# A change to a kernel

A Trainium2 kernel in raw Bass. Each change is traced through the code before it is run; then its result is given, and at the end why.

## The inputs

The reference program's inputs, by name, type and shape:

~~~text
x: float32 [4, 512, 128]
ctx_1024: float32 [4, 32, 128]
L0_xattn_wq: float32 [128, 128]
L0_xattn_bq: float32 [128]
L0_xattn_wk: float32 [128, 128]
L0_xattn_bk: float32 [128]
L0_xattn_wv: float32 [128, 128]
L0_xattn_bv: float32 [128]
L0_xattn_wo: float32 [128, 128]
L0_xattn_bo: float32 [128]
L0_ffn_Wr: float32 [128, 8]
L0_ffn_br: float32 [8]
L0_ffn_W_up: float32 [4, 128, 341]
L0_ffn_b_up: float32 [4, 341]
L0_ffn_W_down: float32 [8, 341, 128]
L0_ffn_b_down: float32 [8, 128]
L1_xattn_Wq: float32 [128, 128]
L1_xattn_Wkv: float32 [256, 128]
L1_xattn_Wout: float32 [128, 128]
L1_ffn_W1: float32 [8, 512, 128]
L1_ffn_b1: float32 [8, 512]
L1_ffn_W2: float32 [8, 128, 512]
L1_ffn_b2: float32 [8, 128]
~~~

## The kernel

This version passes the check below. Parts that the changes do not touch are left out, as marked.

~~~python
from contextlib import ExitStack
import numpy as np
import concourse.bass as bass
from concourse import mybir
B, SEQ, D = 4, 512, 128
KV = 32
P = 128
N_TOK = B * SEQ
TILES = N_TOK // P
TPB = SEQ // P
HEADS = (16, 8)
EXPERTS, GROUPS = 8, 4
CAP = N_TOK // EXPERTS
HALVES = CAP // P
# ... lines 15 to 26 left out
ROW = D + EXPERTS
SLOT_B = 16
BELOW = (SLOT_B - 1) / 2
ROUND = 1.5 * 2.0 ** 27
EPS = 1e-5
WARM0 = 6, 4
KEEP_RAMP = 8
Y_BUFFERS = 3
SPARSE = EXPERTS - 2
DENSE_GROUP = SPARSE // 2
# ... lines 37 to 43 stand in the diff
I16, I32, U32 = mybir.dt.int16, mybir.dt.int32, mybir.dt.uint32
ALU = mybir.AluOpType
ACT = mybir.ActivationFunctionType
X_AXIS = mybir.AxisListType.X
def columns(**widths):
    at, out = 0, {}
    for name, width in widths.items():
# ... lines 51 to 60 stand in the diff
    def __init__(self, engine, semaphore):
        self.engine, self.semaphore, self.count = engine, semaphore, 0
    def step(self, instruction):
        instruction.then_inc(self.semaphore, 1)
        self.count += 1
    def settle(self):
        self.engine.wait_ge(self.semaphore, self.count)
def build(nc, ins, out):
    with ExitStack() as ctx:
        def sb(name, shape, dt=F32):
            return ctx.enter_context(nc.sbuf_tensor(name, shape, dt))
        def sem(name):
            return ctx.enter_context(nc.semaphore(name))
        bank = [ctx.enter_context(nc.psum_tensor(f"bank{i}", [P, 512], F32)) for i in range(8)]
        TX = bank[0]
        ring = bank[1:4]
        score_bank = bank[4:6]
        ctx_bank, sum_bank = bank[6], bank[7]
# ... lines 79 to 82 left out
        dense_ring = bank[0], bank[1], bank[6], bank[7]
        dense_bank = (bank[3], bank[4], bank[0], bank[1]), (bank[7], bank[2], bank[0], bank[1])
        dispatch = nc.dram_tensor("dispatch_rows", [N_TOK, ROW], F32).ap()
        y = [nc.dram_tensor(f"y{i}", [N_TOK, D], F32).ap() for i in range(Y_BUFFERS)]
        c32 = sb("c32", [P, C32_W])
        csm = sb("csm", [P, CSM_W], F16)
        ident_bf = sb("ident_bf", [P, P], BF16)
        c16 = sb("c16", [P, C16_W], F16)
        kbits = sb("kbits", [P, STEPS * 8], I32)
        csum = sb("csum", [P, CSUM_W])
        def k32(name):
            return c32[:, C32[name][0]:C32[name][1]]
# ... lines 95 to 98 left out
        def k16(name):
            return c16[:, C16[name][0]:C16[name][1]]
# ... lines 101 to 103 left out
        rope = [sb(f"rope{a}", [P, 2, SEQ]) for a in range(2)]
# ... lines 105 to 135 left out
        q_ab = sb("q_ab", [P, 2, SEQ])
        q_a, q_b = q_ab[:, 0, :], q_ab[:, 1, :]
        q_t = [sb(f"q_t{i}", [P, SEQ]) for i in range(2)]
        q_tr = [sb(f"q_tr{i}", [P, SEQ], F32R) for i in range(2)]
        m_max = sb("m_max", [P, TPB, 16])
        m_hl = [sb(f"m_hl{i}", [P, TPB, 32], BF16) for i in range(2)]
        m_t = [sb(f"m_t{i}", [P, SEQ], BF16) for i in range(2)]
        probs_all = sb("probs", [P, 4, SEQ])
        probs = [probs_all[:, i, :] for i in range(4)]
        recip = sb("recip", [P, SEQ])
        recip_few = sb("recip_few", [P, P])
        att_t = [sb(f"att_t{i}", [P, SEQ]) for i in range(2)]
# ... lines 148 to 150 left out
        l_sum = sb("l_sum", [P, TILES])
        weight = sb("weight", [P, TILES, EXPERTS])
        cand = sb("cand", [P, EXPERTS, 8], I32)
        hit = [sb(f"hit{i}", [P, EXPERTS, 8]) for i in range(2)]
        above = sb("above", [P, CANDS, TILES, EXPERTS], BF16)
        picks = sb("picks", [P, 2, TILES + 1, EXPERTS], BF16)
# ... lines 157 to 163 stand in the diff
            "p (i k e) -> p i e k", i=2, e=EXPERTS)
        cand_hi = halves(cand[:, :, :], I16)[:, 0, :, :]
        hit_hi = [halves(hit[1][:, :, :], BF16)[:, i, :, :] for i in range(2)]
# ... lines 167 to 175 stand in the diff
        mid_last = (q_t[0], q_t[1], att_t[0], att_t[1])
        mid_one = sb("mid_one", [P, TILES, P])
        dense_gate = sb("dense_gate", [P, TILES, EXPERTS - SPARSE])
        def mid(b, f):
            if f == FT - 1:
                return mid_last[b][:, :]
# ... lines 182 to 186 left out
        y_back = (xn[:, :, :], probs_all[:, :, :].rearrange("p a n -> p (a n)").rearrange("p (t d) -> p t d", d=D))
# ... lines 188 to 191 left out
        expert_out = xn_t[:, :, :].rearrange("p (e h) d -> p e h d", h=HALVES)
        zero = sb("zero", [P, D])
        table_probe = sb("table_probe", [P, 8])
        load = {n: sem(f"load_{n}") for n in (
            "x0", "x1", "x2", "x3", "c32", "c32_first", "csm", "late", "kbits", "w_att0", "att1", "b_row",
# ... lines 197 to 206 left out
        class Attention:
            def __init__(self, a):
# ... lines 209 to 213 left out
                self.scale = float(D // self.heads) ** -0.5
# ... lines 215 to 240 left out
                self.out_psum = sem(f"out_psum_{a}")
                self.resid_done = sem(f"resid_done_{a}")
        att = [Attention(0), Attention(1)]
        bo_added = sem("bo_added")
        ident_ready = sem("ident_ready")
        router_psum, logit_ready, l_exp_ready = sem("router_psum"), sem("logit_ready"), sem("l_exp_ready")
# ... lines 247 to 253 stand in the diff
        gathered = [sem(f"gathered{i}") for i in range(SPARSE)]
        dense_up_psum, dense_mid, mid_ones = sem("dense_up_psum"), sem("dense_mid"), sem("mid_ones")
        dense_psum, dense_added = sem("dense_psum"), sem("dense_added")
        rows_psum, rows_t_ready = sem("rows_psum"), sem("rows_t_ready")
        up_psum, hidden_ready = sem("up_psum"), sem("hidden_ready")
        down_psum, expert_ready = sem("down_psum"), sem("expert_ready")
# ... lines 260 to 271 left out
        def counted_parts(s):
            cut = TILES // 2 if s < UPPER_STEPS else FIRST_WIDE
            return slice(0, cut), slice(cut, TILES)
        def tok(ap):
            return ap.rearrange("(p t) d -> p t d", t=TILES)
        def wait_tokens_early(engine, n, b, j=TPB - 1):
# ... lines 278 to 282 left out
        def wait_tokens_late(engine, n, b, j=TPB - 1):
# ... lines 284 to 289 left out
        def _(sp):
            def get(dst, src, name):
                sp.dma_start(dst, src).then_inc(load[name], 16)
# ... lines 293 to 298 left out
            get(c32[:, FIRST_W:C32_W], ins["c32"][:, FIRST_W:C32_W], "c32")
# ... lines 300 to 302 left out
            get(b_row[:, :], ins["b_row"][None, :].to_broadcast([P, D]), "b_row")
# ... lines 304 to 311 left out
            get(b2b[:, :, :], ins["b2"][None, :, :].to_broadcast([P, GEMMS, D]), "late")
            get(c16[:, :], ins["c16"], "late")
# ... lines 314 to 317 left out
            for i in range(Y_BUFFERS):
                sp.dma_start(tok(y[i]), zero[:, None, :].to_broadcast([P, TILES, D])).then_inc(y_init, 16)
            for b in range(B):
                span = slice(TPB * b, TPB * (b + 1))
                wait_tokens_late(sp, 1, b)
                sp.dma_start(tok(dispatch)[:, span, 0:D], xn[:, span, :]).then_inc(dispatched[0], 16)
            sp.wait_ge(weight_ready, 1)
            sp.dma_start(tok(dispatch)[:, :, D:ROW], weight[:, :, :]).then_inc(dispatched[1], 16)
            def wait_added(i):
                sp.wait_ge(added[i], 16 * HALVES * Y_OF.count(i))
            wait_added(0)
            sp.dma_start(y_back[0], tok(y[0])).then_inc(y_whole, 16)
            sp.wait_ge(expert_ready, HALVES * SPARSE)
# ... lines 331 to 335 left out
            sp.wait_ge(up_psum, SPARSE)
# ... lines 337 to 347 left out
        def pe_transpose_context(pe, L):
            pe.wait_ge(load["ctx"], 16)
            pe.wait_ge(load["c32_first"], 16)
            nc.tensor.transpose(score_bank[0][:, 0:P], ctx_rows[:, :], k32("ident")).then_inc(L.ctx_psum, 1)
        def pe_project_keys(pe, L):
            W = w_att[L.a]
            pe.wait_ge(load["w_att0" if L.a == 0 else "att1"], 16 * (1 + L.a))
# ... lines 355 to 363 left out
                    last = nc.tensor.matmul(L.v_bank[:, b * P:(b + 1) * P], k32("ones"), k32("bv"),
                                            start=False, stop=True)
            last.then_inc(L.v_psum, 1)
        def dve_rotate_keys(dve, chain, L):
# ... lines 368 to 371 left out
            dve.wait_ge(load["rope0" if L.a == 0 else "att1"], 32)
# ... lines 373 to 381 left out
        def dve_first_keys(dve, L):
            dve.wait_ge(load["c32_first"], 16)
            dve.wait_ge(L.k_rot_ready, 1)
            spread_keys(nc.vector, L, 0).then_inc(L.k_bd_dve, 1)
        def dve_values(dve, L):
            dve.wait_ge(load["c32"], 16)
# ... lines 388 to 390 left out
            nc.vector.tensor_tensor(v_bd[:, :, :], vp, mask, ALU.mult).then_inc(L.v_bd_ready, 1)
# ... lines 392 to 402 left out
                last = nc.tensor.transpose(dst[:, j * P:(j + 1) * P], xn[:, TPB * b + j, :], k32("ident"))
# ... lines 404 to 426 left out
        def pe_max_scores(pe, L, b, i):
            width = L.heads * KV
            per = 512 // width
            dst = pe_fill(pe, L, use_max(L, b) + i)
# ... lines 431 to 461 left out
        def pe_spread(pe, L, b):
            dst = last_sum if b == B - 1 else sum_bank
# ... lines 464 to 468 left out
        def act_spread(act, L, b):
# ... lines 470 to 472 left out
            nc.scalar.activation(recip[:, :], (last_sum if b == B - 1 else sum_bank)[:, :],
                                 ACT.Copy).then_inc(L.spread_ready, 1)
        def pe_values(pe, L, b):
# ... lines 476 to 478 left out
            for summing in (False, True):
                if summing:
                    dst = last_sum if last_batch else sum_bank
                    if 1 <= b < B - 1:
                        pe.wait_ge(L.resid_done, b)
                else:
                    dst = last_ctx if last_batch else ctx_bank
                    if 1 <= b < B - 1:
                        pe.wait_ge(L.att_ready, b)
                if summing:
                    pe.wait_ge(load["csum"], 16)
# ... lines 490 to 511 left out
                nc.tensor.matmul(dst[:, :], ksm("ones"), ksm("neg0"), start=True, stop=True)
        def pe_attention(pe, L, n, aside, ramp=None):
# ... lines 514 to 534 left out
            pe.wait_ge(load["csm"], 16)
# ... lines 536 to 589 left out
        def act_tokens(act, n, b, src):
            act.wait_ge(xn_psum[n], b + 1)
            nc.scalar.activation(xn_t[:, TPB * b:TPB * (b + 1), :].rearrange("p j t -> p (j t)"), src[:, :],
                                 ACT.Copy).then_inc(xn_t_ready[n], 1)
        def act_attention(act, L, n, ramp=None):
            def tokens(b):
                act_tokens(act, n, b, sum_bank if b == 1 else TX)
            def rounded_q(b):
                act.wait_ge(L.q_ready, b + 1)
                nc.scalar.activation(q_tr[b % 2][:, :], q_t[b % 2][:, :], ACT.Copy).then_inc(L.qr_ready, 1)
# ... lines 600 to 612 left out
            for b in range(B):
                rows_m = 2 * L.heads
                act.wait_ge(L.m_psum, b + 1)
                nc.scalar.activation(m_t[b % 2][0:rows_m, :], TX[:, :].bitcast(BF16)[0:rows_m, 0:SEQ],
                                     ACT.Copy).then_inc(L.m_t_ready, 1)
# ... lines 618 to 621 left out
                for g in range(L.hg):
# ... lines 623 to 626 left out
                    nc.scalar.activation(probs[v % 4][:, :], score_bank[v % 2][:, :], ACT.Exp,
                                         scale=L.scale).then_inc(L.probs_ready, 1)
# ... lines 629 to 643 left out
        def dve_attention(dve, chain, L, n, resid, early):
            cos, sin = rope[L.a][:, 0, :], rope[L.a][:, 1, :]
            def query(b):
# ... lines 647 to 649 left out
                for i, (dst, table) in enumerate(((q_a, cos), (q_b, sin))):
# ... lines 651 to 655 left out
                    if L.a == 0:
                        nc.vector.scalar_tensor_tensor(dst[:, :], src[:, :], b_col[:, i:i + 1], table,
                                                       ALU.add, ALU.mult).then_inc(read, 1)
                    else:
                        nc.vector.tensor_tensor(dst[:, :], src[:, :], table, ALU.mult).then_inc(read, 1)
# ... lines 661 to 680 left out
            def scale(b):
                dve.wait_ge(L.spread_ready, b + 1)
                nc.vector.tensor_tensor(att_t[b % 2][:, :], (last_ctx if b == B - 1 else ctx_bank)[:, :], recip[:, :],
                                        ALU.mult).then_inc(L.att_ready, 1)
# ... lines 685 to 726 left out
        def act_rough(act, n, b):
# ... lines 728 to 731 left out
            nc.scalar.activation(rstd[:, span], ln_s[:, span], ACT.Exp, scale=-0.5).then_inc(rough_ready, 1)
        def dve_refine(dve, chain, n, b, batches=1):
# ... lines 734 to 742 left out
            chain.step(nc.vector.scalar_tensor_tensor(r, a, 1.5, r, ALU.add, ALU.mult))
            chain.settle()
        def dve_normalise(x, n, t):
            nc.vector.tensor_scalar(xn[:, t, :], x[:, t, :], moments[:, t, 0:1], rstd[:, t:t + 1],
                                    ALU.subtract, ALU.mult).then_inc(xn_dve[n], 1)
        def pool_refine(pool, chain, n, b):
            ops = nc.gpsimd
            span = slice(TPB * b, TPB * (b + 1))
            r, a, v = rstd[:, span], ln_a[:, span], ln_v[:, span]
            pool.wait_ge(moments_ready[n], b + 1)
            chain.step(ops.tensor_scalar(v, moments[:, span, 1], EPS, -0.5, ALU.add, ALU.mult))
            pool.wait_ge(rough_ready, rough_count(n, b))
            chain.step(ops.tensor_tensor(a, r, r, ALU.mult))
            chain.settle()
            chain.step(ops.tensor_tensor(a, a, v, ALU.mult))
            chain.settle()
            chain.step(ops.tensor_scalar(a, a, 1.5, None, ALU.add))
            chain.settle()
            chain.step(ops.tensor_tensor(r, r, a, ALU.mult))
            chain.settle()
        def pool_centre(x, span):
            return nc.gpsimd.tensor_tensor(xn[:, span, :], x[:, span, :],
                                           moments[:, span, 0:1].to_broadcast([P, TPB, D]), ALU.subtract)
        def pool_normalise(pool, chain, x, n, b):
# ... lines 767 to 769 left out
            span = slice(TPB * b, TPB * (b + 1))
            chain.step(pool_centre(x, span))
            chain.settle()
            nc.gpsimd.tensor_tensor(xn[:, span, :], xn[:, span, :], rstd[:, span][:, :, None].to_broadcast([P, TPB, D]),
                                    ALU.mult).then_inc(xn_pool[n], 1)
        @block.gpsimd
        def _(pool):
# ... lines 777 to 782 left out
            for i in range(2):
                chain.settle()
                chain.step(P_.memset(hidden[i][BIAS_ROW:P, FT - 1, :], 1.0))
            chain.settle()
# ... lines 787 to 794 left out
            pool.wait_ge(load["c32_first"], 16)
# ... lines 796 to 801 left out
            pool.wait_ge(load["b_row"], 16)
            for b in range(B):
                P_.tensor_tensor(x_add[:, TPB * b:TPB * (b + 1), :], x_in[:, TPB * b:TPB * (b + 1), :],
                                 b_row[:, None, :].to_broadcast([P, TPB, D]), ALU.add).then_inc(bo_added, 1)
# ... lines 806 to 811 left out
            pool.wait_ge(att[1].k_bd_pool, 1 + B)
            for b in range(B):
                if b >= 1:
                    pool.wait_ge(mid_ones, b)
                P_.memset(mid(b, FT - 1)[BIAS_ROW:P, :], 1.0).then_inc(mid_ones, 1)
            def gather(e):
# ... lines 818 to 824 stand in the diff
                        rows[:, h * SPARSE + e, :], None, dispatch,
                        bass.IndirectOffsetOnAxis(ap=slot_token[:, c:c + 1].bitcast(U32), axis=0)).then_inc(gathered[e], 16)
            def add(e):
                pool.wait_ge(expert_ready, HALVES * (e + 1))
                earlier = Y_OF[:e].count(Y_OF[e])
                first = earlier == 0
                if first:
                    pool.wait_ge(y_init, 16 * Y_BUFFERS)
                else:
                    pool.wait_ge(added[Y_OF[e]], 16 * HALVES * earlier)
                for h in range(HALVES):
                    c = h * EXPERTS + e
                    P_.indirect_dma_start(
                        y[Y_OF[e]],
                        bass.IndirectOffsetOnAxis(ap=slot_token[:, c:c + 1].bitcast(U32), axis=0),
                        expert_out[:, e, h, :], None,
                        compute_op=ALU.bypass if first else ALU.add).then_inc(added[Y_OF[e]], 16)
            pool.wait_ge(mid_ones, B)
            for e in range(SPARSE):
                gather(e)
            for e in range(SPARSE):
                add(e)
            pool.wait_ge(xn_dve[2], 2 * TPB)
            for b in range(2, B):
                span = slice(TPB * b, TPB * (b + 1))
# ... lines 850 to 853 left out
            def add_bias(b):
                P_.tensor_tensor(x_add[:, TPB * b:TPB * (b + 1), :].rearrange("p (g t) d -> p g t d", t=TPG),
                                 x_mid[:, TPB * b:TPB * (b + 1), :].rearrange("p (g t) d -> p g t d", t=TPG),
                                 c21[:, 2 * b:2 * b + 2, :][:, :, None, :].to_broadcast([P, 2, TPG, D]),
                                 ALU.add).then_inc(x3c_ready, 1)
            def final(b):
                span = slice(TPB * b, TPB * (b + 1))
# ... lines 861 to 864 left out
            for half in range(2):
                chain.step(P_.tensor_tensor(c21[:, 4 * half:4 * half + 4, :], c21[:, 4 * half:4 * half + 4, :],
                                            b2b[:, 4 * half:4 * half + 4, :], ALU.add))
            chain.settle()
# ... lines 869 to 873 left out
            pool_centre(x_mid, slice(TPB * (B - 2), TPB * (B - 1))).then_inc(xn_pool[3], 1)
# ... lines 875 to 880 left out
        def _(act):
            def get(dst, src, name):
                act.dma_start(dst, src).then_inc(load[name], 16)
# ... lines 884 to 887 left out
            get(c32[:, 0:FIRST_W], ins["c32"][:, 0:FIRST_W], "c32_first")
# ... lines 889 to 895 left out
            nc.scalar.activation(
                ctx_t[:, :, :, :],
                score_bank[0][:, 0:P].rearrange("p (b k) -> p b k", b=B)[:, :, None, :].to_broadcast([P, B, 4, KV]),
                ACT.Copy).then_inc(att[0].ctx_t_ready, 1)
            act_tokens(act, 0, 0, TX)
            act_rough(act, 0, 1)
            nc.scalar.activation(ident_bf[:, :], k32("ident"), ACT.Copy).then_inc(ident_ready, 1)
            act_attention(act, att[0], 0)
            def combined(g):
                act.wait_ge(w21_psum, g + 1)
                nc.scalar.activation(w21[:, g, :], w21_bank[g % 2][:, 0:D], ACT.Copy).then_inc(w21_ready, 1)
# ... lines 907 to 913 left out
            load_table(ACT.Silu)
            act.wait_ge(att[0].out_psum, B)
            for u in range(DENSE_UPS):
                b, f = u // FT, u % FT
                n = P if f < FT - 1 else F_LAST
# ... lines 919 to 932 stand in the diff
                    act.wait_ge(up_psum, e - 1)
                nc.scalar.activation(rows_t[e % 2][:, :], bank[e % 2][:, 0:CAP], ACT.Copy).then_inc(rows_t_ready, 1)
            copy_rows(0)
            for e in range(SPARSE):
                if e + 1 < SPARSE:
# ... lines 938 to 941 left out
                pair = bank[2 + 2 * (e % 2)], bank[3 + 2 * (e % 2)]
# ... lines 943 to 948 left out
            for g in range(GEMMS):
                half = g // 4
                nc.scalar.activation(c_one[half][:, g % 4, :], bank[4][:, half * D:(half + 1) * D], ACT.Copy,
                                     scale=k32("crow")[:, g:g + 1]).then_inc(c_one_ready, 1)
            combined(WHILE_LN)
            act_rough(act, 2, 0)
            def ramp(step):
                if step == 0:
                    act.wait_ge(w21_psum, GEMMS)
                    nc.scalar.activation(w21[:, WHILE_LN + 1:GEMMS, :].rearrange("p g d -> p (g d)"), bank[5][:, :],
                                         ACT.Copy).then_inc(w21_ready, 1)
                else:
                    half = step - 1
                    act.wait_ge(cb_psum, half + 1)
                    nc.scalar.activation(c21[:, 4 * half:4 * half + 4, :].rearrange("p g d -> p (g d)"),
                                         (ring[2], ctx_bank)[half][:, :], ACT.Copy).then_inc(c21_copied, 1)
            act_attention(act, att[1], 2, ramp)
            for b in range(2):
                act.wait_ge(fin_psum, b + 1)
                nc.scalar.activation(xn[:, TPB * b:TPB * (b + 1), :].rearrange("p j d -> p (j d)"), fin_bank[b][:, :],
                                     ACT.Copy).then_inc(fin_copied, 1)
# ... lines 970 to 974 left out
        def _(dve):
            chain = Chain(dve, dve_step)
            V = nc.vector
            dve.wait_ge(load["x0"], 16)
# ... lines 979 to 982 left out
            dve.wait_ge(load["x1"], 16)
            dve_moments(chain, 0, x_in, 1)
            dve_rotate_keys(dve, chain, att[0])
            def early0(step):
# ... lines 987 to 990 left out
                else:
                    dve.wait_ge(load[f"x{step}"], 16)
# ... lines 993 to 998 left out
            lp = bank[5][:, 0:TILES * EXPERTS].rearrange("p (t e) -> p t e", t=TILES)
            chain.step(V.tensor_reduce(l_max[:, :], lp, X_AXIS, ALU.max))
            chain.settle()
            V.tensor_tensor(logit[:, :, :], lp, l_max[:, :, None].to_broadcast([P, TILES, EXPERTS]),
                            ALU.subtract).then_inc(logit_ready, 1)
            dve.wait_ge(l_exp_ready, 1)
            chain.step(V.tensor_reduce(l_sum[:, :], l_exp[:, :, :], X_AXIS, ALU.add))
            chain.settle()
            chain.step(V.reciprocal(l_sum[:, :], l_sum[:, :]))
            chain.settle()
            V.tensor_tensor(weight[:, :, :], l_exp[:, :, :], l_sum[:, :, None].to_broadcast([P, TILES, EXPERTS]),
                            ALU.mult).then_inc(weight_ready, 1)
            dve.wait_ge(weight_ready, 1)
            dve.wait_ge(load["kbits"], 16)
            chain.step(V.tensor_copy(weight_hi[:, :, :], weight[:, :, :].bitcast(BF16)[:, :, 1:2 * EXPERTS:2]))
            between = {1: lambda: dve_values(dve, att[1])}
            for s in range(STEPS):
# ... lines 1016 to 1020 left out
                step_bits = (kbits[:, s * 8:(s + 1) * 8].bitcast(I16)[:, 1:16:2] if upper else
                             kbits[:, s * 8:(s + 1) * 8])[:, :, None].to_broadcast([P, 8, EXPERTS])
                tried_k = tried.rearrange("p e k -> p k e")
                if s == 0:
                    chain.step(V.tensor_copy(tried_k, step_bits))
                    chain.step(V.memset(base, 0.0))
                else:
                    chain.step(V.tensor_tensor(tried_k, base.bitcast(bits_type).rearrange("p e o -> p o e")
                                               .to_broadcast([P, 8, EXPERTS]), step_bits, ALU.bitwise_or))
                chain.settle()
                cf = tried_k[:, 1:8, :].bitcast(value_type)
                for part in counted_parts(s):
                    n = part.stop - part.start
                    V.tensor_tensor(above[:, :, part, :],
                                    tokens[:, None, part, :].to_broadcast([P, CANDS, n, EXPERTS]),
                                    cf[:, :, None, :].to_broadcast([P, CANDS, n, EXPERTS]),
# ... lines 1037 to 1040 left out
                cnt = bank[2][:, 0:CANDS * EXPERTS].rearrange("p (k e) -> p k e", k=CANDS)
                chain.step(V.scalar_tensor_tensor(found[s % 2].rearrange("p e k -> p k e")[:, 1:8, :], cnt, float(CAP), cf,
                                                  ALU.is_ge, ALU.mult))
                chain.settle()
                chain.step(V.tensor_reduce(after[(s + 1) % 2][:, :, 0:1], found[s % 2][:, :, :], X_AXIS, ALU.max))
                chain.settle()
            limit = hit_w[STEPS % 2][:, :, 0:1].rearrange("p e o -> p o e").to_broadcast([P, TILES, EXPERTS])
            V.tensor_tensor(picks[:, 0, 0:TILES, :], weight[:, :, :], limit, ALU.is_gt).then_inc(picks_ready, 1)
            V.tensor_tensor(picks[:, 1, 0:TILES, :], weight[:, :, :], limit, ALU.is_equal).then_inc(picks_ready, 1)
            dve.wait_ge(picks_ready, 2)
            chain.step(V.tensor_scalar(pos_far[:, :, :, :], picks[:, :, 0:TILES, :], -4096.0, 4096.0 - BELOW, ALU.mult, ALU.add))
            chain.settle()
            dve.wait_ge(prefix_ready, 1)
            pre = bank[5][:, 0:2 * (TILES + 1) * EXPERTS].rearrange("p (k t e) -> p k t e", k=2, t=TILES + 1)
            chain.step(V.tensor_tensor(pos_k[:, :, :, :], pre[:, :, 0:TILES, :], pos_far[:, :, :, :], ALU.add))
            chain.settle()
            chain.step(V.tensor_tensor(pos_k[:, 1, :, :], pos_k[:, 1, :, :],
                                       pre[:, 0, TILES:TILES + 1, :].to_broadcast([P, TILES, EXPERTS]), ALU.add))
            chain.settle()
            chain.step(V.tensor_tensor(pos_a[:, :, :], pos_k[:, 0, :, :], pos_k[:, 1, :, :], ALU.min))
            chain.settle()
            chain.step(V.tensor_scalar(pos_h[:, 0, :, :], pos_a[:, :, :], ROUND, ROUND, ALU.add, ALU.subtract))
# ... lines 1063 to 1090 stand in the diff
                    t = TPB * b + j
                    V.scalar_tensor_tensor(x_in[:, t, :], dense_bank[i][b][:, j * D:(j + 1) * D], dense_gate[:, t, i:i + 1],
                                           base[:, t, :], ALU.mult, ALU.add).then_inc(dense_added, 1)
            def scale_rows(e):
                dve.wait_ge(down_psum, e + 1)
                for h in range(HALVES):
                    V.tensor_scalar(expert_out[:, e, h, :], bank[6 + e % 2][:, h * D:(h + 1) * D],
                                    rows[:, h * SPARSE + e, D + e:D + e + 1], None, ALU.mult).then_inc(expert_ready, 1)
            def add_back(i, ready, span):
                dve.wait_ge(ready, 16)
                chain.step(V.tensor_tensor(x_in[:, span, :], x_in[:, span, :], y_back[i][:, span, :], ALU.add))
            chain.settle()
            for b in range(B):
                dense_sum(0, b, x_mid)
            dve.wait_ge(dense_added, TILES)
            dense_sum(1, 0, x_in)
            for e in range(SPARSE - 1):
                scale_rows(e)
            dense_sum(1, 1, x_in)
            scale_rows(SPARSE - 1)
# ... lines 1111 to 1113 left out
            add_back(0, y_whole, slice(0, TILES))
            chain.settle()
            for i in range(2):
                add_back(1, y_half[i], slice(TILES // 2 * i, TILES // 2 * (i + 1)))
            chain.settle()
            def sum_up(b):
                span = slice(TPB * b, TPB * (b + 1))
                dve.wait_ge(y_loaded[b], 16)
                V.tensor_tensor(x_in[:, span, :], x_in[:, span, :], y_last(b), ALU.add).then_inc(x2_ready, 1)
# ... lines 1123 to 1139 left out
            for t in range(TILES - TPB, TILES):
                V.tensor_scalar(xn[:, t, :], x_mid[:, t, :], moments[:, t, 0:1], None,
                                ALU.subtract).then_inc(xn_dve[3], 1)
            dve_refine(dve, chain, 3, B - 2, 2)
            for b in (B - 2, B - 1):
                dve.wait_ge(x3c_ready, b + 1)
                dve.wait_ge(fin_psum, b + 1)
                for j in range(TPB):
# ... lines 1148 to 1151 left out
                    V.scalar_tensor_tensor(xn[:, t, :], src[:, j * D:(j + 1) * D], rstd[:, t:t + 1],
                                           x_add[:, t, :], ALU.mult, ALU.add).then_inc(fin_ready, 1)
        @block.tensor
        def _(pe):
# ... lines 1156 to 1162 left out
            def combined(g):
                if g == 0:
                    pe.wait_ge(load["ffn1"], 48)
# ... lines 1166 to 1168 left out
                if g <= WHILE_LN:
                    dst = w21_bank[g % 2][:, 0:D]
                else:
                    dst = bank[5][:, (g - WHILE_LN - 1) * D:(g - WHILE_LN) * D]
                for k in range(OT):
                    last = nc.tensor.matmul(dst, w1[:, g, k, :], w2t[:, g, k, :], start=(k == 0), stop=(k == OT - 1))
# ... lines 1175 to 1178 left out
            def dense_up(u):
                b, f = u // FT, u % FT
                if u == 0:
                    pe.wait_ge(load["experts"], 48)
                if u >= 4:
                    pe.wait_ge(dense_mid, u - 3)
# ... lines 1185 to 1187 left out
            def dense_down(i, t):
                b, j = t // TPB, t % TPB
                pe.wait_ge(dense_mid, FT * (b + 1))
                if i == 0 and t == 0:
                    pe.wait_ge(mid_ones, B)
                    pe.wait_ge(att[1].v_bd_ready, 1)
                for f in range(FT):
                    last = nc.tensor.matmul(dense_bank[i][b][:, j * D:(j + 1) * D], mid(b, f)[:, j * P:(j + 1) * P],
                                            w_down[:, SPARSE + i, f, :], start=(f == 0), stop=(f == FT - 1))
                if j == TPB - 1:
                    last.then_inc(dense_psum, 1)
            def dense_down_batch(i, b):
                for t in range(TPB * b, TPB * (b + 1)):
                    dense_down(i, t)
            def route(b):
                pe.wait_ge(xn_t_ready[1], b + 1)
                for t in range(TPB * b, TPB * (b + 1)):
                    last = nc.tensor.matmul(bank[5][:, t * EXPERTS:(t + 1) * EXPERTS], xn_t[:, t, :], wr[:, 0:EXPERTS],
                                            start=False, stop=True, skip_group_check=True)
                return last
            pe.wait_ge(load["router"], 32)
            nc.tensor.matmul(bank[5][:, 0:TILES * EXPERTS], k32("ones"), br[:, :], start=True, stop=True,
# ... lines 1210 to 1219 left out
            def bias_rows(half):
                for k in range(OT):
                    for q in range(4):
                        g = 4 * half + q
                        last = nc.tensor.matmul(bank[4][32 * q:32 * q + 32, half * D:(half + 1) * D], b1c[:, k, :],
# ... lines 1225 to 1227 left out
            def bias_everywhere(half):
                pe.wait_ge(c_one_ready, 4 * (half + 1))
                nc.tensor.matmul((ring[2], ctx_bank)[half][:, :], k32("ones"),
                                 c_one[half].rearrange("p g d -> p (g d)"),
                                 start=True, stop=True).then_inc(cb_psum, 1)
            for s in range(STEPS):
                for t in range(TILES):
                    for i, part in enumerate(counted_parts(s)):
                        if t == part.start:
                            pe.wait_ge(above_ready, 2 * s + 1 + i)
                    last = nc.tensor.matmul(bank[2][:, 0:CANDS * EXPERTS], ksm("ones"), above[:, :, t, :],
# ... lines 1239 to 1241 left out
                if STEPS - TPB <= s:
                    dense_down(0, s - (STEPS - TPB))
            pe.wait_ge(picks_ready, 2)
            pre = bank[5][:, 0:2 * (TILES + 1) * EXPERTS].rearrange("p (k t e) -> p k t e", k=2, t=TILES + 1)
            nc.tensor.matmul(pre, ksm("tri"), picks[:, :, :, :], start=True, stop=True)
            for t in range(TILES):
                last = nc.tensor.matmul(pre[:, :, t + 1:TILES + 1, :], ksm("ones"),
                                        picks[:, :, t:t + 1, :].to_broadcast([P, 2, TILES - t, EXPERTS]),
                                        start=False, stop=True, skip_group_check=True)
            last.then_inc(prefix_ready, 1)
# ... lines 1252 to 1274 stand in the diff
                if e < 2:
                    pe.wait_ge(dense_added, TPB * (3 + e))
                for h in range(HALVES):
                    last = nc.tensor.transpose(bank[e % 2][:, h * P:(h + 1) * P], rows[:, h * SPARSE + e, 0:D],
                                               k32("ident"))
                last.then_inc(rows_psum, 1)
            def up(e):
                pe.wait_ge(rows_t_ready, e + 1)
                if e >= 2:
                    pe.wait_ge(hidden_ready, FT * (e - 1))
                else:
                    pe.wait_ge(dense_added, TPB * (1 + e))
                pair = bank[2 + 2 * (e % 2)], bank[3 + 2 * (e % 2)]
# ... lines 1288 to 1291 left out
            def down(e):
                if e >= 2:
                    pe.wait_ge(expert_ready, HALVES * (e - 1))
                pe.wait_ge(hidden_ready, FT * (e + 1))
                for h in range(HALVES):
                    for f in range(FT):
                        last = nc.tensor.matmul(bank[6 + e % 2][:, h * D:(h + 1) * D], hidden[e % 2][:, f, h * P:(h + 1) * P],
# ... lines 1299 to 1303 left out
            for e in range(SPARSE):
                if e + 1 < SPARSE:
                    up(e + 1)
                if e + 2 < SPARSE:
# ... lines 1308 to 1310 left out
                if e == SPARSE - 1:
# ... lines 1312 to 1315 left out
            for half in range(2):
                bias_rows(half)
            for g in range(WHILE_LN, GEMMS):
                combined(g)
            def ramp():
                pe.wait_ge(w21_ready, WHILE_LN + 1)
                for half in range(2):
                    bias_everywhere(half)
                pe.wait_ge(w21_ready, WHILE_LN + 2)
                pe.wait_ge(c21_copied, 1)
            def combined_ffn(b):
# ... lines 1327 to 1329 left out
                for j in range(TPB):
                    t = TPB * b + j
                    dst = last_sum if b == B - 1 and j >= TPB // 2 else fin_bank[b]
                    last = nc.tensor.matmul(dst[:, j * D:(j + 1) * D], xn_t[:, t, :], w21[:, t // TPG, :],
# ... lines 1334 to 1342 left out
def _rope_table(heads, interleaved):
# ... lines 1344 to 1346 left out
    e = np.arange(D) % hd
    if interleaved:
        freq = np.exp(-np.arange(dim, dtype=f4) * f4(np.log(f4(10000.0))) / f4(dim)).astype(f4)
        which, sign = e // 2, np.where(e % 2, 1.0, -1.0)
    else:
        freq = (f4(1.0) / np.power(f4(10000.0), np.arange(0, hd, 2, dtype=f4) / f4(hd))).astype(f4)
        which, sign = e % dim, np.where(e < dim, -1.0, 1.0)
    ang = (np.arange(SEQ, dtype=f4)[None, :] * freq[which][:, None]).astype(f4)
    return np.stack([np.cos(ang), np.sin(ang) * sign[:, None]], axis=1).astype(f4)
def _swap(heads, interleaved):
    hd = D // heads
    c = np.arange(D)
    return c ^ 1 if interleaved else np.where(c % hd < hd // 2, c + hd // 2, c - hd // 2)
def _constants():
    p = np.arange(P)
    ke = np.arange(P)
    hd = [D // h for h in HEADS]
    c32 = np.zeros((P, C32_W), np.float32)
    def put(dst, table, name, value):
        dst[:, table[name][0]:table[name][1]] = value
    put(c32, C32, "ident", np.eye(P))
    for a in range(2):
# ... lines 1369 to 1375 stand in the diff
    csum = np.zeros((P, CSUM_W), np.float32)
    for a in range(2):
        h = HEADS[a]
        m = np.arange(32 * h // 4)
        put(csum, CSUM, f"sum{a}", (m % 32)[None, :] % h == 4 * (m // 32)[None, :] + p[:, None] // KV)
        c, e = np.arange(4 * P) // P, np.arange(4 * P) % P
        put(csum, CSUM, f"spread{a}", (p[:, None] // 32 == c[None, :]) & (p[:, None] % 32 == e[None, :] // hd[a]))
    csm = np.zeros((P, CSM_W), np.float16)
    put(csm, CSM, "tri", p[:, None] < ke[None, :])
    put(csm, CSM, "ones", 1.0)
    for a in range(2):
        h = HEADS[a]
# ... lines 1388 to 1399 stand in the diff
    kbits = np.ascontiguousarray(np.broadcast_to(bits, (P, STEPS * 8)))
    return c32, csum, csm, c16, kbits
def kernel(**inputs):
    import concourse.bacc as bacc
    from concourse.bass_utils import run_bass_kernel_spmd
    g = {k: np.asarray(v) for k, v in inputs.items()}
    c32, csum, csm, c16, kbits = _constants()
    c32[0, C32["bv"][0]:C32["bv"][1]] = g["L0_xattn_bv"]
    sw = [_swap(HEADS[0], True), _swap(HEADS[1], False)]
    def stack(ws):
        return np.ascontiguousarray(np.stack(ws, axis=1))
# ... lines 1411 to 1414 left out
    w_up = np.pad(g["L0_ffn_W_up"], ((0, 0), (0, 0), (0, pad_f))).reshape(GROUPS, D, FT, P).transpose(1, 0, 2, 3)
    b_up = np.pad(g["L0_ffn_b_up"], ((0, 0), (0, pad_f))).reshape(GROUPS, FT, P).transpose(2, 0, 1)
    w_down = np.pad(g["L0_ffn_W_down"], ((0, 0), (0, pad_f), (0, 0))).reshape(EXPERTS, FT, P, D).transpose(2, 0, 1, 3).copy()
    w_down[BIAS_ROW, :, FT - 1, :] = g["L0_ffn_b_down"]
    arrays = {
        "x": g["x"].reshape(TILES, P, D).transpose(1, 0, 2), "ctx": g["ctx_1024"].reshape(B * KV, D),
        "c32": c32, "csum": csum, "csm": csm, "c16": c16, "kbits": kbits,
# ... lines 1422 to 1427 left out
        "br": np.pad(np.tile(g["L0_ffn_br"], TILES).reshape(1, TILES * EXPERTS), ((0, P - 1), (0, 0))),
        "w_up": w_up, "b_up": b_up, "w_down": w_down,
        "w1": g["L1_ffn_W1"].reshape(GEMMS, OT, P, D).transpose(2, 0, 1, 3),
        "w2t": g["L1_ffn_W2"].transpose(0, 2, 1).reshape(GEMMS, OT, P, D).transpose(2, 0, 1, 3),
        "b1c": np.repeat(g["L1_ffn_b1"].reshape(GEMMS, OT, P).transpose(2, 1, 0), 1, axis=2),
        "b2": g["L1_ffn_b2"],
    }
    b1 = np.zeros((P, OT, 32), np.float32)
# ... lines 1436 to 1446 left out
    return np.ascontiguousarray(r.results[0]["out"].transpose(1, 0, 2)).reshape(B, SEQ, D)
~~~

## The check

Each version is built for the chip and then run in the instruction-level simulator with its race detector on. The run must end, and the outputs must be finite and agree with the reference within bounds. A version can fail by a data race, a semaphore race, a deadlock, NaN or inf, wrong values, a read of memory that it has not written, or a refusal by the build. The simulator fills memory that was never written with NaN and refuses most reads of bytes that still belong to an earlier tile.

## Change 1, to the kernel above

~~~diff
--- before.py
+++ after.py
@@ -37,7 +37,10 @@
 Y_OF = (0, 1, 2, 0, 1, 2)
 DENSE_UPS = B * FT
 WHILE_LN = 3
-DENSE_EARLY = 10
+DENSE_EARLY = 7
+PARTS = 2
+PER = SPARSE // PARTS
+PART_ROWS = SLOT_B * PER
 LN_EXP = "natural_log_exp_and_others"
 F32, F32R = mybir.dt.float32, mybir.dt.float32r
 BF16, F16 = mybir.dt.bfloat16, mybir.dt.float16
@@ -51,10 +54,10 @@
         out[name] = (at, at + width)
         at += width
     return out, at
-C32, C32_W = columns(ident=P, head0=16, head1=8, four0=4, four1=4, bv=P, ones=P, vmask0=P, vmask1=P, expert=P, crow=8)
+C32, C32_W = columns(ident=P, head0=16, head1=8, four0=4, four1=4, bv=P, ones=P, vmask0=P, vmask1=P, expert=PART_ROWS, crow=8)
 CSUM, CSUM_W = columns(sum0=P, sum1=2 * 32, spread0=4 * P, spread1=4 * P)
 CSM, CSM_W = columns(tri=P, ones=P, neg0=4 * P, neg1=2 * P)
-C16, C16_W = columns(iota_a=P, iota_b=P, token=TILES * P, place=8 * P)
+C16, C16_W = columns(iota_a=PART_ROWS, iota_b=PART_ROWS, token=TILES * PART_ROWS, place=8 * P)
 FIRST_W = C32["vmask0"][0]
 W_Q, W_QS, W_K, W_KS, W_V, W_O = range(6)
 class Chain:
@@ -157,7 +160,6 @@
         pos_a = sb("pos_a", [P, TILES, EXPERTS])
         pos_k = sb("pos_k", [P, 2, TILES, EXPERTS])
         pos_far = sb("pos_far", [P, 2, TILES, EXPERTS])
-        token_number = sb("token_number", [P, TILES])
         pos_h = sb("pos_h", [P, 2, TILES, EXPERTS], F16)
         weight_hi = pos_h[:, 0, :, :].bitcast(BF16)
         halves = lambda words, dt: words.rearrange("p e k -> p (e k)").bitcast(dt).rearrange(
@@ -167,9 +169,10 @@
         by_candidate = lambda words: words.rearrange("p e k -> p (e k)").rearrange("p (k e) -> p e k", e=EXPERTS)
         cand_w = by_candidate(cand[:, :, :])
         hit_w = [by_candidate(hit[i][:, :, :]) for i in range(2)]
-        onehot_a, onehot_b = (probs_all[:, 2 * i:2 * i + 2, :].rearrange("p a n -> p (a n)").bitcast(F16)
-                              .rearrange("p (t a e) -> p t a e", t=TILES, a=16) for i in range(2))
-        ids = sb("ids", [P, P], F16)
+        onehot_a, onehot_b = ([probs_all[:, 2 * i + part, :].bitcast(F16)[:, 0:TILES * PART_ROWS]
+                               .rearrange("p (t a e) -> p t a e", t=TILES, a=SLOT_B) for part in range(PARTS)]
+                              for i in range(2))
+        ids = sb("ids", [PART_ROWS, PARTS, PART_ROWS], F16)
         slot_token = sb("slot_token", [P, HALVES * EXPERTS], I32)
         rows = (probs_all[:, :, :].rearrange("p a n -> p (a n)")[:, 0:SPARSE * HALVES * ROW]
                 .rearrange("p (c r) -> p c r", r=ROW))
@@ -247,7 +250,7 @@
         weight_ready = sem("weight_ready")
         above_ready, counted = sem("above_ready"), sem("counted")
         picks_ready, prefix_ready = sem("picks_ready"), sem("prefix_ready")
-        numbered, onehot_ready = sem("numbered"), sem("onehot_ready")
+        onehot_ready = sem("onehot_ready")
         ids_place_psum, ids_slots_ready = sem("ids_place_psum"), sem("ids_slots_ready")
         dispatched = [sem(f"dispatched{i}") for i in range(2)]
         y_init = sem("y_init")
@@ -818,7 +821,8 @@
                 if e == 0:
                     pool.wait_ge(dispatched[0], 16 * B)
                     pool.wait_ge(dispatched[1], 16)
-                    pool.wait_ge(ids_slots_ready, 2)
+                if e % PER == 0:
+                    pool.wait_ge(ids_slots_ready, 2 * (e // PER) + 2)
                 for h in range(HALVES):
                     c = h * EXPERTS + e
                     P_.indirect_dma_start(
@@ -919,14 +923,6 @@
                 act.wait_ge(dense_up_psum, u + 1)
                 nc.scalar.activation(mid(b, f)[0:n, :], dense_ring[u % 4][0:n, :], ACT.Silu,
                                      bias=b_up[0:n, DENSE_GROUP, f:f + 1]).then_inc(dense_mid, 1)
-            act.wait_ge(load["late"], 32)
-            nc.scalar.activation(token_number[:, :], k16("token").rearrange("p (t n) -> p t n", t=TILES)[:, :, 0],
-                                 ACT.Copy).then_inc(numbered, 1)
-            act.wait_ge(numbered, 1)
-            act.wait_ge(onehot_ready, 1)
-            for t in range(TILES // 2):
-                nc.scalar.activation(onehot_b[:, t, :, :], onehot_b[:, t, :, :], ACT.Copy,
-                                     scale=token_number[:, t:t + 1]).then_inc(numbered, 1)
             def copy_rows(e):
                 act.wait_ge(rows_psum, e + 1)
                 if e >= 2:
@@ -1063,28 +1059,39 @@
             chain.settle()
             chain.step(V.tensor_tensor(pos_h[:, 1, :, :], pos_a[:, :, :], pos_h[:, 0, :, :], ALU.subtract))
             chain.settle()
+            dve.wait_ge(load["late"], 32)
+            digits = [k16(name).rearrange("p (a e) -> p a e", e=PER)[:, None, :, :].to_broadcast([P, TILES, SLOT_B, PER])
+                      for name in ("iota_a", "iota_b")]
+            token = k16("token").rearrange("p (t a e) -> p t a e", t=TILES, a=SLOT_B)
+            def onehot(dst, i, part):
+                return V.tensor_tensor(dst[part],
+                                       pos_h[:, i, :, PER * part:PER * (part + 1)][:, :, None, :]
+                                       .to_broadcast([P, TILES, SLOT_B, PER]), digits[i], ALU.is_equal)
+            def numbers(part):
+                V.tensor_tensor(onehot_b[part], onehot_b[part], token, ALU.mult).then_inc(onehot_ready, 1)
+            def own(part):
+                dve.wait_ge(ids_place_psum, 2 * part + 1)
+                V.tensor_tensor(ids[:, part, :], bank[6 - part][0:PART_ROWS, 0:PART_ROWS], k32("expert")[0:PART_ROWS, :],
+                                ALU.mult).then_inc(ids_slots_ready, 1)
+            def slots(part):
+                dve.wait_ge(ids_place_psum, 2 * part + 2)
+                V.tensor_copy(slot_token[:, :].rearrange("p (h e) -> p h e", h=HALVES)[:, :, PER * part:PER * (part + 1)],
+                              bank[7 - 5 * part][:, 0:HALVES * PER].rearrange("p (h e) -> p h e", h=HALVES)
+                              ).then_inc(ids_slots_ready, 1)
+            chain.step(onehot(onehot_b, 1, 0))
+            chain.settle()
+            numbers(0)
+            onehot(onehot_a, 0, 0).then_inc(onehot_ready, 1)
+            chain.step(onehot(onehot_b, 1, 1))
+            own(0)
+            chain.settle()
+            numbers(1)
+            slots(0)
+            onehot(onehot_a, 0, 1).then_inc(onehot_ready, 1)
             chain.step(V.scalar_tensor_tensor(dense_gate[:, :, :], pos_a[:, :, SPARSE:], float(CAP) - BELOW - 0.5,
                                               weight[:, :, SPARSE:], ALU.is_lt, ALU.mult))
-            dve.wait_ge(load["late"], 32)
-            digits = [k16(name).rearrange("p (a e) -> p a e", e=EXPERTS)[:, None, :, :].to_broadcast([P, TILES // 2, 16, EXPERTS])
-                      for name in ("iota_a", "iota_b")]
-            token = k16("token").rearrange("p (t a e) -> p t a e", t=TILES, a=16)
-            def onehot(dst, i, half):
-                return V.tensor_tensor(dst[:, half, :, :],
-                                       pos_h[:, i, half, :][:, :, None, :].to_broadcast([P, TILES // 2, 16, EXPERTS]),
-                                       digits[i], ALU.is_equal)
-            first, second = slice(0, TILES // 2), slice(TILES // 2, TILES)
-            onehot(onehot_b, 1, first).then_inc(onehot_ready, 1)
-            onehot(onehot_a, 0, first).then_inc(onehot_ready, 1)
-            chain.step(onehot(onehot_b, 1, second))
-            chain.settle()
-            V.tensor_tensor(onehot_b[:, second, :, :], onehot_b[:, second, :, :], token[:, second, :, :],
-                            ALU.mult).then_inc(onehot_ready, 1)
-            onehot(onehot_a, 0, second).then_inc(onehot_ready, 1)
-            dve.wait_ge(ids_place_psum, 1)
-            V.tensor_tensor(ids[:, :], bank[6][:, 0:P], k32("expert"), ALU.mult).then_inc(ids_slots_ready, 1)
-            dve.wait_ge(ids_place_psum, 2)
-            V.tensor_copy(slot_token[:, :], bank[7][:, 0:HALVES * EXPERTS]).then_inc(ids_slots_ready, 1)
+            own(1)
+            slots(1)
             def dense_sum(i, b, base):
                 dve.wait_ge(dense_psum, B * i + b + 1)
                 for j in range(TPB):
@@ -1252,23 +1259,30 @@
             dense_up(DENSE_UPS - 1)
             for t in range(TPB, DENSE_EARLY):
                 dense_down(0, t)
-            for t in range(TILES):
-                if t % 8 == 0:
-                    pe.wait_ge(onehot_ready, 2 if t == 0 else 4)
-                    pe.wait_ge(numbered, 1 + TILES // 2)
-                last = nc.tensor.matmul(bank[6][:, 0:P], onehot_b[:, t, :, :], onehot_a[:, t, :, :],
-                                        start=(t == 0), stop=(t == TILES - 1))
-            last.then_inc(ids_place_psum, 1)
-            pe.wait_ge(ids_slots_ready, 1)
-            by_a = ids[:, :].rearrange("p (h l e) -> p l h e", h=HALVES, l=8)
-            for l in range(8):
-                last = nc.tensor.matmul(bank[7][:, 0:HALVES * EXPERTS].rearrange("p (h e) -> p h e", h=HALVES),
-                                        k16("place")[:, l * P:(l + 1) * P], by_a[:, l, :, :],
-                                        start=(l == 0), stop=(l == 7))
-            last.then_inc(ids_place_psum, 1)
-            for t in range(DENSE_EARLY, TILES):
+            def slots_of(part):
+                pe.wait_ge(onehot_ready, 2 * part + 2)
+                if part == 0:
+                    pe.wait_ge(dense_mid, DENSE_UPS)
+                for t in range(TILES):
+                    last = nc.tensor.matmul(bank[6 - part][0:PART_ROWS, 0:PART_ROWS], onehot_b[part][:, t, :, :],
+                                            onehot_a[part][:, t, :, :], start=(t == 0), stop=(t == TILES - 1))
+                last.then_inc(ids_place_psum, 1)
+            def place(part):
+                pe.wait_ge(ids_slots_ready, 2 * part + 1)
+                by_a = ids[:, part, :].rearrange("p (h l e) -> p l h e", h=HALVES, l=8)
+                dst = bank[7 - 5 * part][:, 0:HALVES * PER].rearrange("p (h e) -> p h e", h=HALVES)
+                for l in range(8):
+                    last = nc.tensor.matmul(dst, k16("place")[0:PART_ROWS, l * P:(l + 1) * P], by_a[:, l, :, :],
+                                            start=(l == 0), stop=(l == 7))
+                last.then_inc(ids_place_psum, 1)
+            slots_of(0)
+            place(0)
+            dense_down(0, DENSE_EARLY)
+            slots_of(1)
+            place(1)
+            for t in range(DENSE_EARLY + 1, TILES):
                 dense_down(0, t)
-            pe.wait_ge(ids_slots_ready, 2)
+            pe.wait_ge(ids_slots_ready, 2 * PARTS)
             dense_down_batch(1, 0)
             def transpose_rows(e):
                 pe.wait_ge(gathered[e], 16 * HALVES)
@@ -1369,7 +1383,7 @@
         put(c32, C32, f"head{a}", p[:, None] // hd[a] == np.arange(HEADS[a])[None, :])
         put(c32, C32, f"four{a}", (p[:, None] // hd[a]) % 4 == np.arange(4)[None, :])
         put(c32, C32, f"vmask{a}", (ke[None, :] // hd[a]) % 4 == p[:, None] // KV)
-    put(c32, C32, "expert", p[:, None] % EXPERTS == ke[None, :] % EXPERTS)
+    put(c32, C32, "expert", p[:, None] % PER == np.arange(PART_ROWS)[None, :] % PER)
     gemm = np.arange(GEMMS)
     put(c32, C32, "crow", p[:, None] == (32 * (gemm % 4) + gemm)[None, :])
     put(c32, C32, "ones", 1.0)
@@ -1388,12 +1402,12 @@
         col = np.arange(h * KV)
         put(csm, CSM, f"neg{a}", -1.0 * ((p[:, None] < 2 * h) & (p[:, None] % h == col[None, :] // KV)))
     c16 = np.zeros((P, C16_W), np.float16)
-    put(c16, C16, "iota_a", np.repeat(SLOT_B * np.arange(16), EXPERTS)[None, :])
-    put(c16, C16, "iota_b", np.repeat(np.arange(16) - BELOW, EXPERTS)[None, :])
-    put(c16, C16, "token", (np.arange(TILES)[None, :, None] + TILES * p[:, None, None] + np.zeros((1, 1, P))).reshape(P, -1))
+    put(c16, C16, "iota_a", np.repeat(SLOT_B * np.arange(SLOT_B), PER)[None, :])
+    put(c16, C16, "iota_b", np.repeat(np.arange(SLOT_B) - BELOW, PER)[None, :])
+    put(c16, C16, "token", (np.arange(TILES)[None, :, None] + TILES * p[:, None, None] + np.zeros((1, 1, PART_ROWS))).reshape(P, -1))
     place = np.zeros((P, 8, P))
     for l in range(8):
-        place[:, l, :] = ke[None, :] == 16 * l + p[:, None] // EXPERTS
+        place[:, l, :] = ke[None, :] == 16 * l + p[:, None] // PER
     put(c16, C16, "place", place.reshape(P, -1))
     shifts = BITS * (STEPS - 1 - np.arange(STEPS))
     bits = (np.arange(8)[None, :] << shifts[:, None]).reshape(1, -1).astype(np.int32)
~~~

### Trace

1. Hunks in the diff's order.
 - Constants: `DENSE_EARLY` goes from 10 to 7. New values are `PARTS = 2`, `PER = 6 // 2 = 3` and `PART_ROWS = 16 * 3 = 48`.
 - Column tables: `expert`, `iota_a` and `iota_b` become 48 wide, and `token` becomes 16 * 48.
 - SBUF: `token_number` is dropped. `onehot_a` and `onehot_b` become lists of two views of `probs_all`. `ids` becomes [48, 2, 48] F16. The `rows` view of `probs_all` is unchanged.
 - Semaphores: `numbered` is removed.
 - Pool `gather`: the wait on `ids_slots_ready` becomes 2 for e=0 and 4 for e=3.
 - ACT: the token numbering is removed.
 - DVE: one-hots, `own` and `slots` run per part, on banks 6 and 5 for ids and 7 and 2 for slots.
 - PE: `slots_of` and `place` run per part, and the final wait becomes 4.
 - Host: `expert`, `iota`, `token` and `place` are regrouped by 3.

2. Table widths. `FIRST_W = C32["vmask0"][0]` lies before `expert`, so it does not move. The token view `"p (t a e)"` with t=16 and a=16 gives e=3, since 768 = 16*16*3. Token numbers reach 15 + 16*127 = 2047, which fp16 holds exactly. `place` tests `ke == 16*l + p // 3`. Row p of `ids` is (b, e) with b = p // 3, for p up to 47, so the regrouping agrees. `p % 3 == col % 3` keeps only products of the same expert. Columns (a e), with a = (h l), split into 2*8*3 = 48. The values are consistent.

3. Semaphore walk. DVE: `numbers(0)` raises `onehot_ready` to 1 and `onehot_a[0]` raises it to 2. PE `slots_of(0)` waits for 2, then for `dense_mid` DENSE_UPS, and raises `ids_place_psum` to 1. DVE `own(0)` waits for 1 and raises `ids_slots_ready` to 1. PE `place(0)` waits for 1 and raises `ids_place_psum` to 2. DVE `numbers(1)` makes `onehot_ready` 3, `slots(0)` waits for 2 and raises `ids_slots_ready` to 2, and `onehot_a[1]` makes `onehot_ready` 4. PE `slots_of(1)` waits for 4 and raises `ids_place_psum` to 3. `own(1)` gives slots 3, `place(1)` gives psum 4, and `slots(1)` gives slots 4. No cycle appears. Each of these semaphores is incremented by one engine only, so no wait here can be met by a different engine's increment.

4. Same-engine hazards on DVE. The Trainium skill's Vector engine page says the DRAIN does not make a same-engine read-after-write safe. `chain.step(onehot(onehot_b, 1, 0))` is followed by `chain.settle()` before `numbers(0)`. The part 1 step is settled after `own(0)` and before `numbers(1)`. The `dense_gate` step has no immediate settle, but the printed `chain.settle()` before `for b in range(B): dense_sum(0, b, x_mid)` closes it.

5. PSUM. Banks 6 and 7 belong to `dense_ring`. Does ACT still read them when `slots_of(0)` starts? The removed `numbered` wait used to imply that it did not. `pe.wait_ge(dense_mid, DENSE_UPS)` now covers every ring read. Bank 5 held `pre`. DVE reads it before settling `pos_k`, and `onehot_ready` 4 follows that. Bank 2 held `cnt`, whose reads end before `picks`. While `slots(0)` reads bank 7, PE uses bank 4 (`dense_down(0, 7)`, t=7, b=1), then bank 5. `place(1)` writes bank 2. Bank 7 is written again by `dense_down_batch(1, 0)` and bank 2 by `up(0)`, both after `pe.wait_ge(ids_slots_ready, 2 * PARTS)`. Closed.

6. Dense order. Tiles 4..6 run early, 7 after `place(0)`, and 8..15 after `place(1)`. Each runs once, and `dense_psum` still rises once per batch in order. DVE reaches `dense_sum` only after `slots(1)`, which needs only `place(1)`. No deadlock.

7. Memory of the one-hots, in fp32 words of the flattened `probs_all` (4 * 512 = 2048 per partition). Each view is 768 fp16 = 384 words.
 - `onehot_a[0]`: 0..383
 - `onehot_a[1]`: 512..895
 - `onehot_b[0]`: 1024..1407
 - `onehot_b[1]`: 1536..1919

 Each view fits its 512-word slice.

8. The same bytes hold `rows = (probs_all ...)[:, 0:SPARSE * HALVES * ROW]`, with `ROW = D + EXPERTS` = 136 and chunk c at words 136c..136c+135. `gather(e)` writes `rows[:, h * SPARSE + e, :]`.
 - e=0: c=0 at 0..135, c=6 at 816..951.
 - e=1: c=1 at 136..271, c=7 at 952..1087.
 - e=2: c=2 at 272..407, c=8 at 1088..1223.
 - e=3: c=3 at 408..543, c=9 at 1224..1359.
 - e=5: c=5 at 680..815, c=11 at 1496..1631.

 Question: does any of the first three gathers touch part 1's one-hots? Chunk 6 starts at 816, below 896, so `gather(0)` with h=1 covers words 816..895 of `onehot_a[1]`. That is 80 words, the last 160 fp16 of the view, in tiles 12 to 15 (tile t starts at word 512 + 24t).

9. Is there an order? Pool waits before that gather on `mid_ones` B, `dispatched[0]`, `dispatched[1]` and `ids_slots_ready` 2. The value 2 comes from `slots(0)`. On DVE the next line is `onehot(onehot_a, 0, 1).then_inc(onehot_ready, 1)`, which writes 512..895. PE then reads `onehot_a[part][:, t, :, :]` in `slots_of(1)` for t up to 15. Neither the write nor the reads come before value 2 of `ids_slots_ready`, and neither waits on `gathered[0]`. The gather's DMA write and the DVE write therefore touch the same bytes with nothing between them, as do the DMA write and the PE reads.

10. Does the removed guard explain why this was safe? The old gather waited for `ids_slots_ready` 2, which then came after all one-hot matmuls. Now only e=3 waits for 4, so gathers 3..5 are ordered. Gathers 1 and 2 touch only part 0's one-hots, which are finished: `slots(0)` waits for `ids_place_psum` 2, which follows the reads of `slots_of(0)`. The overlap is exactly `gather(0)`, h=1.

11. Remaining places. `slot_token` columns 3..5 and 11..13 are written by `slots(1)`, while early gathers read 0..2 and 8..10, so the bytes are disjoint. `place` reads c16 on PE without its own load wait, but `ids_slots_ready` follows DVE's `dve.wait_ge(load["late"], 32)`. The 48-partition operands start at partition 0 and the output is [48, 48] in one bank, which is legal.

12. Weighing. One fault stands: the DMA of `gather(0)`, h=1, into words 816..951 against DVE's write and PE's reads of `onehot_a[1]` at 512..895. No semaphore orders them in any schedule, so a race detector should report it even if the timing is kind. Corrupted token numbers could follow, but only as a consequence. The forecast is a data race in SBUF.

Verdict before the run: it fails with a data race (chance of passing: 4 in 100).

### Result

The version failed with a data race.

~~~text
RaceCondition: Single-core race (core 0)
WRITE(probs) without proper synchronization with prior op WRITE(probs) which is DVE instruction #210, but this WRITE is only synchronized with DVE instructions through #209. The current op is SDMA packets on SWDGE queue 0 (qPoolDynamic) engines 0,1,2,3,4,5,6,7,8,9,10,11,12,13,14,15 (#1 on engine 0).
Prior Instruction I-1098 : DVE TensorTensor out=[dt.float16@probs_set+1024:[[4096, 128], [1, 768]]] in=[dt.float16@pos_h_set+3:[[256, 128], [8, 16], [0, 16], [1, 3]], dt.float16@c16_set:[[1888, 128], [0, 16], [1, 48]]] op=AluOpType.is_equal  update:S[onehot_ready]++1
Current Instruction I-247 :  PL DMACopy out=[dt.float32@probs_set+816:[[2048, 128], [1, 136]]] in=[dt.float32@dispatch_rows_set:[[136, 2048], [1, 136]], dt.uint32@slot_token_set+8:[[16, 128], [1, 1]], R[Pool_last_index_245]] queue=qPoolDynamic mode=Copy oob_is_err=True cce_op=AluOpType.bypass single_packet=False ant_dge_precooked=False  update:S[gathered0]+=16
~~~

## Trying a fix

Steps 8 and 9 found it. I-247 is `gather(0)`, h=1: words 816 to 951. I-1098 writes `onehot_a[1]` from half-word 1024, words 512 to 895. The repair must move part 1's one-hots off rows 0 to 2 and 6 to 8, keeping the early gathers.

~~~diff
--- before.py
+++ after.py
@@ -170,5 +170,7 @@
         cand_w = by_candidate(cand[:, :, :])
         hit_w = [by_candidate(hit[i][:, :, :]) for i in range(2)]
-        onehot_a, onehot_b = ([probs_all[:, 2 * i + part, :].bitcast(F16)[:, 0:TILES * PART_ROWS]
+        onehot_a, onehot_b = ([probs_all[:, :, :].rearrange("p a n -> p (a n)").bitcast(F16)
+                               [:, (8 * SEQ - 2 * TILES * PART_ROWS) * part + TILES * PART_ROWS * i:]
+                               [:, 0:TILES * PART_ROWS]
                                .rearrange("p (t a e) -> p t a e", t=TILES, a=SLOT_B) for part in range(PARTS)]
                               for i in range(2))
~~~

Part 0's views now hold words 0 to 767 and part 1's hold 1280 to 2047. The first three gathers write 0 to 407 and 816 to 1223, so they meet only part 0's finished views. The last three still wait for 4. The four views stay disjoint and inside the 2048 words that the passing kernel's one-hots filled, so no space is added. The risk left is a second fault that the early stop hid. Chance of passing: 86 in 100.

The patched version passed the check.

The run confirms that the new offsets remove the race and leave the outputs within bounds; the patched version was not run on a chip. The patch cures the fault, since the early gathers and the part 1 one-hots no longer share a word. It adds no wait and gives up no part of the change. Holding every gather for `ids_slots_ready` 4 would also order the accesses, but would give up the early gathers.

## Why change 1 failed

Two accesses to one SBUF range, at least one of them a write, need an order between them. The message reports two writes without that order. The Trainium skill's architecture page calls unsynced concurrent access a real hazard, so a chip could lose either write. In the original kernel every gather waited for `ids_slots_ready` 2, which came after all one-hot matmuls had ended.

The trace in hindsight. The forecast was right. Steps 8 and 9 decided it, and the message confirms the same bytes and the same DVE write. The recount of 80 shared words, 160 fp16, in tiles 12 to 15 holds, and step 10 is right that gathers 1 and 2 touch no one-hots but part 0's. The patched version passed while keeping the semaphore walk, the PSUM banks and the 48-wide tables, which settles the doubts of steps 2 to 6 in the simulator. The PE reads against the DMA, also named in step 9, follow from the code; no message showed them, and the patch removes them too.

To carry over. When a wait is split so that early DMAs may start before later parts are computed, list the word ranges of every view of the shared buffer, and check each early DMA's chunk against the parts still to be written or read.
